# A change to a kernel

A Trainium2 kernel in raw Bass. Each change is traced through the code before it is run; then its result is given, and at the end why.

## The inputs

From the reference program:

~~~python
kernel_name = 'mk_flamingo_gated_d2_seqx_r4_8d3de0'
~~~

The reference program's inputs, by name, type and shape:

~~~text
x: float32 [16, 256, 256]
ctx_1024: float32 [16, 256, 256]
g_xattn: float32 [2]
g_ffn: float32 [2]
L0_xattn_Wq: float32 [256, 256]
L0_xattn_Wk: float32 [256, 256]
L0_xattn_Wv: float32 [256, 256]
L0_ffn_gate_w: float32 [32, 256]
L0_ffn_e_bias: float32 [32]
L0_ffn_up_w: float32 [32, 128, 256]
L0_ffn_down_w: float32 [32, 256, 128]
L0_ffn_shared_up_w: float32 [512, 256]
L0_ffn_shared_down_w: float32 [256, 512]
L1_xattn_wq: float32 [256, 256]
L1_xattn_bq: float32 [256]
L1_xattn_wk: float32 [256, 256]
L1_xattn_bk: float32 [256]
L1_xattn_wv: float32 [256, 256]
L1_xattn_bv: float32 [256]
L1_xattn_wo: float32 [256, 256]
L1_xattn_bo: float32 [256]
L1_ffn_W_fc: float32 [1024, 256]
L1_ffn_W_proj: float32 [256, 1024]
~~~

## The kernel

This version passes the check below. Parts that the changes do not touch are left out, as marked.

~~~python
from contextlib import ExitStack
import numpy as np
import concourse.bass as bass
from concourse import mybir
F32 = mybir.dt.float32
F16 = mybir.dt.float16
ALU = mybir.AluOpType
ACT = mybir.ActivationFunctionType
AX_X = mybir.AxisListType.X
P = 128
NB, SEQ, D = 16, 256, 256
DT = D // P
PAIR = 2
# ... lines 14 to 22 left out
HEADS, HD = 16, 16
# ... lines 24 to 29 left out
SM = 16.0
# ... lines 31 to 34 left out
    at = 0
# ... lines 36 to 57 left out
        self.sem = sem
# ... lines 59 to 61 left out
def wait(eng, sem, value):
    if not isinstance(value, int) or value > 0:
        eng.wait_ge(sem, value)
class Banks:
# ... lines 66 to 76 left out
    def wait_free(self, eng, g, step):
        wait(eng, self.reader(step), self.read_at(g, step, 0))
    def wait_full(self, eng, g, step):
        eng.wait_ge(self.full, self.full_at(g, step))
    def wait_read(self, eng, g, step):
        eng.wait_ge(self.reader(step), self.read_at(g, step))
# ... lines 83 to 109 left out
def build(nc, x, ctx, gates, weights0, weights1, consts, ebias, bqk, bv, bo, x_mid, den_mid, out):
    with ExitStack() as whole:
        sem = lambda name: whole.enter_context(nc.semaphore(name))
# ... lines 113 to 207 left out
        with ExitStack() as first:
# ... lines 209 to 262 left out
            preset = sem("a_preset")
# ... lines 264 to 402 left out
            def moments_of(dve, sig, src):
                for tt in range(TT):
                    nc.vector.bn_stats(stats[:, tt, :], src[:, tt, :])
                dve.drain()
                for tt in range(TT):
                    nc.vector.bn_aggr(moments[:, tt, :], stats[:, tt, :])
                dve.drain()
# ... lines 410 to 492 left out
            def router(dve, g):
                V = nc.vector
                def done(ins):
                    dve.drain()
                yield
                ring.wait_read(dve, g, "logits_t")
                done(V.tensor_scalar(expo[:, :, :], expo[:, :, :], 1.0, None, ALU.add))
                done(V.reciprocal(score[:, :, :], expo[:, :, :]))
                done(V.tensor_tensor(biased[:, :, :], score[:, :, :],
# ... lines 502 to 504 left out
                V.tensor_tensor(pair_hi[:, :, :], four[:, :, 0:2], four[:, :, 2:4], ALU.max)
                done(V.tensor_tensor(pair_lo[:, :, :], four[:, :, 0:2], four[:, :, 2:4], ALU.min))
                V.tensor_tensor(best[:, 0, :], pair_hi[:, :, 0], pair_hi[:, :, 1], ALU.max)
                V.tensor_tensor(best[:, 1, :], pair_hi[:, :, 0], pair_hi[:, :, 1], ALU.min)
                done(V.tensor_tensor(best[:, 2, :], pair_lo[:, :, 0], pair_lo[:, :, 1], ALU.max))
                done(V.tensor_tensor(best[:, 1, :], best[:, 1, :], best[:, 2, :], ALU.max))
                done(V.tensor_tensor(g_pad[:, :, 0:EXPERT_GROUPS], best[:, 0, :].rearrange("p (t g) -> p t g", t=TT),
                                     best[:, 1, :].rearrange("p (t g) -> p t g", t=TT), ALU.add))
                yield
                for tt in range(TT):
                    ins = V.max(top8[:, tt, :], g_pad[:, tt, :])
                done(ins)
                for tt in range(TT):
                    ins = V.match_replace(g_out[:, tt, :], top8[:, tt, :], g_pad[:, tt, :], -BIG)
                done(ins)
                yield
                done(V.tensor_scalar(g_mask[:, :, :], g_out[:, :, 0:EXPERT_GROUPS], -BIG, None, ALU.is_equal))
                for tt in range(TT):
                    ins = V.tensor_tensor(e_pad[:, tt, 0:EXPERTS].rearrange("p (g f) -> p g f", f=4),
# ... lines 524 to 527 left out
                for tt in range(TT):
                    ins = V.max(top8[:, tt, :], e_pad[:, tt, :])
                done(ins)
                for tt in range(TT):
                    ins = V.match_replace(e_out[:, tt, :], top8[:, tt, :], e_pad[:, tt, :], -BIG)
                done(ins)
                yield
                done(V.scalar_tensor_tensor(out=chosen[:, :, :], in0=e_out[:, :, 0:EXPERTS], scalar=-BIG,
                                            in1=score[:, :, :], op0=ALU.is_equal, op1=ALU.mult))
                done(V.tensor_reduce(total[:, :], chosen[:, :, :], AX_X, ALU.add))
                done(V.tensor_scalar(total[:, :], total[:, :], 1e-20, None, ALU.add))
                done(V.reciprocal(total[:, :], total[:, :]))
                V.scalar_tensor_tensor(out=combine[:, :, :], in0=chosen[:, :, :], scalar=ROUTED_SCALE,
# ... lines 541 to 668 left out
            def both(eng, attend, experts, beside_last=lambda eng: iter(())):
                for _ in attend(eng, 0, 0):
                    pass
                with eng.Fori(0, GROUPS // 2 - 1) as i:
                    for j in range(2):
                        run(experts(eng, i, j), attend(eng, i + j, 1 - j))
                last = GROUPS // 2 - 1
                run(experts(eng, last, 0), attend(eng, last, 1))
                run(experts(eng, last, 1), beside_last(eng))
# ... lines 678 to 691 left out
            def _(pe):
                pe.wait_ge(preset, 1)
# ... lines 694 to 698 left out
            def _(dve):
# ... lines 700 to 702 left out
                nc.vector.memset(e_pad[:, :, EXPERTS:], BIG).then_inc(preset, 1)
                dve.wait_ge(preset, 1)
# ... lines 705 to 714 left out
        with ExitStack() as second:
# ... lines 716 to 718 left out
            xn = sb("xn1", [P, TT, D], to=second)
            stats = sb("stats1", [P, TT, 6], to=second)
            moments = sb("moments1", [P, TT, 2], to=second)
            var_eps = sb("var_eps1", [P, TT], to=second)
            rstd = sb("rstd1", [P, TT], to=second)
            xt_hi, xt_lo = (sb(f"xt1_{n}", [P, DT, T], F16, second) for n in ("hi", "lo"))
            ct_hi, ct_lo = (sb(f"ct1_{n}", [P, DT, T], F16, second) for n in ("hi", "lo"))
            qk = sb("qk", [P, 2, T], to=second)
            qk_hi, qk_lo = ([sb(f"qk_{n}{p}", [P, 4, T], F16, second) for p in range(2)] for n in ("hi", "lo"))
            v_one = [sb(f"v_one{p}", [P, TT, HEADS, 2 * HD], to=second) for p in range(2)]
            q_stack, k_stack = ([sb(f"{n}_stack{b}", [P, HEADS, SEQ], F16, second) for b in range(PAIR)] for n in "qk")
            row_max = sb("row_max", [P, 2, HEADS], to=second)
            max_hi, max_lo = (sb(f"max_{n}", [HEADS, SEQ], F16, second) for n in ("hi", "lo"))
            NPR = 4
            prob = sb("prob", [P, NPR, 2, SEQ], to=second)
            mixed = sb("mixed", [P, 2, 2 * SEQ], to=second)
            den = sb("den_rows", [P, 4 * 4 * SEQ // P], to=second)
            den_inv = sb("den_inv", [P, 4 * 4 * SEQ // P], to=second)
            inverse = sb("inverse", [P, 2, 2 * SEQ], to=second)
            att = sb("att", [P, 2, 2 * SEQ], to=second)
            att_hi, att_lo = (sb(f"att_{n}", [P, 4, SEQ], F16, second) for n in ("hi", "lo"))
            proj = sb("proj", [P, 2, D], to=second)
            xf_hi, xf_lo = (sb(f"xf1_{n}", [P, DT, T], F16, second) for n in ("hi", "lo"))
            relu = sb("relu1", [P, 2, T], to=second)
            hid = sb("hid1", [P, 2, T], to=second)
            hid_hi, hid_lo = (sb(f"hid1_{n}", [P, 2, T], F16, second) for n in ("hi", "lo"))
            drive, leak, spike, spikes = (sb(n, [P, TT * D], to=second) for n in ("drive", "leak", "spike", "spikes"))
            mem = [sb(f"mem{k}", [P, TT * D], to=second) for k in range(2)]
            acc, ubank = psum[0:2], psum[2]
            heads = range(HEADS)
            ROW = HEADS + 5
            SLOTS = PAIR * ROW
            MAX = tuple(b * ROW for b in range(PAIR))
            TURN = tuple(b * ROW + HEADS for b in range(PAIR))
            MIX_LAG = 2
            firsts = Banks(psum[3:5], sem("b_first_full"), [sem(f"b_first_read{b}") for b in range(2)],
                           [s for b in range(PAIR) for s in (*(f"{b}max{h}" for h in heads), f"{b}turn")])
            seconds = Banks(psum[5:6], sem("b_second_full"), [sem("b_second_read")],
                            [f"{b}exp{h}" for b in range(PAIR) for h in heads])
            FRONT = {s: 2 + 2 * n for n, s in enumerate(("ctx0", "ctx1", "k0", "k1", "x0", "x1", "q0", "q1", "v0", "v1"))}
            front = Banks(psum[6:7], sem("b_front_full"), [sem("b_front_read")], list(FRONT))
            MIXED = tuple((b + 2) * ROW for b in range(PAIR))
            DIVIDE = (MIXED[0] + 5, MIXED[1] + 6)
            WO = (DIVIDE[1] - 1, DIVIDE[1] + 3)
            NORM, F_AT, UP_AT, UP_STEP, DOWN_LAG = WO[1] + 2, WO[1] + 5, WO[1] + 9, 4, 6
            DRIVE_AT = UP_AT + UP_STEP * (FC - 1) + DOWN_LAG + 1
            FIRE_STEP = 3
            def fire_slot(k, c):
                return DRIVE_AT + 4 + FIRE_STEP * (2 * (k - 2) + c) // 2
            FIRED_AT = fire_slot(STEPS, 1) + 2
            tail = Banks(psum[7:8], sem("b_tail_full"), [sem("b_tail_read")],
                         ["wo0", "wo1", "f0", "f1"] + [f"up{f}" for f in range(FC)])
            TAIL_TURNS = (FIRED_AT + 1) // SLOTS
            x_in, ctx_in, res_in, x_out = (sem(f"b_{n}") for n in ("x_in", "ctx_in", "res_in", "x_out"))
            norm = Signal(sem("b_norm"), ["var0", "xn0"])
            norm_f = Signal(sem("b_norm_f"), ["var0", "xn0"])
            rsqrt, rsqrt_f = Signal(sem("b_rsqrt"), ["0"]), Signal(sem("b_rsqrt_f"), ["0"])
            front_hi = Signal(sem("b_front_hi"), ["ctx0", "ctx1", "k0", "k1", "x0", "x1", "q0", "q1"])
            front_lo = Signal(sem("b_front_lo"), ["k0", "k1", "q0", "q1"])
            values = Signal(sem("b_values"), range(TT))
            stacked = [sem(f"b_stacked{b}") for b in range(PAIR)]
            STACKED = 6 * 16
            max_high = Signal(sem("b_max_high"), ["0max", "1max"])
            max_stacked = sem("b_max_stacked")
            mixing = Signal(sem("b_mixing"), [f"{b}head{h}" for b in range(PAIR) for h in heads])
            mix_read = Signal(sem("b_mix_read"), [f"{b}{n}" for b in range(PAIR) for n in range(2)])
            den_in, den_saved, inverse_in = sem("b_den_in"), sem("b_den_saved"), sem("b_inverse_in")
            inverted = Signal(sem("b_inverted"), range(PAIR))
            att_done = Signal(sem("b_att_done"), range(PAIR))
            att_high = Signal(sem("b_att_high"), range(PAIR))
            att_low = Signal(sem("b_att_low"), range(PAIR))
            x_mixed = Signal(sem("b_x_mixed"), range(PAIR))
            tail_hi = Signal(sem("b_tail_hi"), ["f0", "f1"])
            hid_done = Signal(sem("b_hid_done"), range(FC))
            hid_hi_done = Signal(sem("b_hid_hi_done"), range(FC))
            hid_lo_done = Signal(sem("b_hid_lo_done"), range(FC))
            down_done = Signal(sem("b_down_done"), range(FC))
            driven = Signal(sem("b_driven"), range(2))
            potential = Signal(sem("b_potential"), [(k, c) for k in range(2, STEPS + 1) for c in range(2)])
# ... lines 798 to 804 stand in the diff
                           hid_lo_done, down_done, driven, potential, over, counted, fired)
# ... lines 806 to 812 stand in the diff
                    if exists(g + 1):
# ... lines 814 to 819 stand in the diff
                    for k in range(TAIL_TURNS, TAIL_TURNS + 2):
                        beside(i * 2 + k, k % 2)
                for g in range(GROUPS - 1, GROUPS + TAIL_TURNS):
                    beside(g, g % 2)
            def in_turn(turn, steps):
                for slot, work, *args in sorted(steps, key=lambda s: s[0]):
                    if slot // SLOTS == turn:
                        yield slot % SLOTS
                        work(*args)
            def load(sp, g):
                sp.dma_start(ctx_tok[:, :, :], ctx[g]).then_inc(ctx_in, 16)
                sp.dma_start(x_tok[:, :, :], x_mid[g]).then_inc(x_in, 16)
            def stack(sp, g, p, b):
                for stack, first_tile, roles in ((k_stack, 0, (qk_hi, qk_hi, qk_lo)), (q_stack, 2, (qk_hi, qk_lo, qk_hi))):
                    for r, part in enumerate(roles):
                        sp.dma_start(stack[b][r * HD:(r + 1) * HD, :, :],
                                     part[p][:, first_tile:first_tile + 2, b * SEQ:(b + 1) * SEQ]).then_inc(stacked[b], 16)
            def stack_max(sp, g, b):
                firsts.wait_read(sp, g, f"{b}turn")
                sp.dma_start(q_stack[b][96:97, :, :], max_hi[:, :]).then_inc(max_stacked, 16)
                sp.dma_start(q_stack[b][97:98, :, :], max_lo[:, :]).then_inc(max_stacked, 16)
            def invert(sp, g, b):
                n = g * PAIR + b + 1
                sp.wait_ge(mix_read.sem, mix_read.at(g, f"{b}1"))
                sp.dma_start(den[:, :], mixed[HD:HD + 97:32, :, :]).then_inc(den_in, 16)
                sp.wait_ge(inverted.sem, inverted.at(g, b))
                sp.dma_start(den_mid[b].rearrange("c (r k) -> (c r) k", k=den.shape[1]), den_inv[:, :]).then_inc(den_saved, 16)
                sp.wait_ge(den_saved, 16 * n)
                for c in range(4):
                    sp.dma_start(inverse[32 * c:32 * c + 32, :, :].rearrange("p n q -> p (n q)"),
                                 den_mid[b, c].partition_broadcast(32)).then_inc(inverse_in, 16)
# ... lines 851 to 857 stand in the diff
                        sp.sem_inc(passed, 1)
                        seconds.wait_full(sp, g - 1, f"{b}exp{HEADS - 1}")
                    stack(sp, g, p, b)
                def beside(g, p):
                    if exists(g - 1):
                        stack_max(sp, g - 1, 0)
                    if exists(g + 1):
                        sp.wait_ge(norm.sem, norm.at(g, "xn0"))
                        sp.sem_inc(passed, 1)
                        front.wait_full(sp, g, "ctx1")
                        load(sp, g + 1)
                    if exists(g - 2):
                        invert(sp, g - 2, 1)
                    if exists(g):
                        stacks(g, p, 0)
                    if exists(g - 1):
                        stack_max(sp, g - 1, 1)
                        invert(sp, g - 1, 0)
                    if exists(g):
                        stacks(g, p, 1)
                for g in range(TAIL_TURNS):
                    beside(g, g % 2)
                with sp.Fori(0, (GROUPS - 1 - TAIL_TURNS) // 2) as i:
                    for k in range(TAIL_TURNS, TAIL_TURNS + 2):
                        beside(i * 2 + k, k % 2)
                for g in range(GROUPS - 1, GROUPS + 3):
                    beside(g, g % 2)
                sp.wait_ge(x_out, HEAD + 16 * GROUPS)
            def front_pe(pe, g, p):
                def fill(step):
                    front.wait_free(pe, g, step)
                    return front.bank(step)
                for dt in range(DT):
                    yield FRONT[f"ctx{dt}"]
                    if dt == 0:
                        pe.wait_ge(ctx_in, 16 * (g + 1))
                    transposes(pe, fill(f"ctx{dt}"), ctx_tok, dt).then_inc(front.full, 1)
                def project(s, a_hi, a_lo, src):
                    for m in range(2):
                        yield FRONT[f"{s}{m}"]
                        b = fill(f"{s}{m}")
                        front.wait_read(pe, g, f"{src}1")
                        product(pe, b[:, :], [(weight(w_hi, f"w{s}1", dt * D + m * P, P),
                                               weight(w_lo, f"w{s}1", dt * D + m * P, P),
                                               a_hi[:, dt, :], a_lo[:, dt, :]) for dt in range(DT)]) \
                            .then_inc(front.full, 1)
                yield from project("k", ct_hi, ct_lo, "ctx")
                for dt in range(DT):
                    yield FRONT[f"x{dt}"]
                    pe.wait_ge(norm.sem, norm.at(g, "xn0"))
                    transposes(pe, fill(f"x{dt}"), xn, dt).then_inc(front.full, 1)
                yield from project("q", xt_hi, xt_lo, "x")
                for n in range(2):
                    yield FRONT[f"v{n}"]
                    b = fill(f"v{n}")
                    for half in range(2):
                        tt = 2 * n + half
                        mm = product(pe, b[:, half * D:(half + 1) * D],
                                     [(ct_hi[:, dt, tt * P:(tt + 1) * P], ct_lo[:, dt, tt * P:(tt + 1) * P],
                                       weight(w_hi, "wv1", dt * D, D), weight(w_lo, "wv1", dt * D, D))
                                      for dt in range(DT)])
                    mm.then_inc(front.full, 1)
            def attention_pe(pe, g, p):
                def maxima(b, h):
                    if h == 0:
                        pe.wait_ge(stacked[b], (g + 1) * STACKED)
                    firsts.wait_free(pe, g, f"{b}max{h}")
                    bank = firsts.bank(f"{b}max{h}")
                    for qt in range(2):
                        mm = pe.matmul(bank[:, qt * SEQ:(qt + 1) * SEQ], q_stack[b][0:96, h, qt * P:(qt + 1) * P],
                                       k_stack[b][0:96, h, :], start=True, stop=True)
                    mm.then_inc(firsts.full, 1)
                def turn(b):
                    for h in (HEADS - 2, HEADS - 1):
                        firsts.wait_read(pe, g, f"{b}max{h}")
                    bank = firsts.bank(f"{b}turn")
                    for qt in range(2):
                        mm = pe.transpose(bank[0:HEADS, qt * P:(qt + 1) * P], row_max[:, qt, :], ident)
                    mm.then_inc(firsts.full, 1)
                def scores(g, b, h):
                    if h == 0:
                        pe.wait_ge(max_stacked, (g * PAIR + b + 1) * 32)
                    seconds.wait_free(pe, g, f"{b}exp{h}")
                    bank = seconds.bank(f"{b}exp{h}")
                    for kt in range(2):
                        mm = pe.matmul(bank[:, kt * SEQ:(kt + 1) * SEQ], k_stack[b][0:98, h, kt * P:(kt + 1) * P],
                                       q_stack[b][0:98, h, :], start=True, stop=True)
                    mm.then_inc(seconds.full, 1)
                def mix(g, p, b, h):
                    n, half, c = h // 8, (h // 4) % 2, h % 4
                    if h == 0:
                        pe.wait_ge(values.sem, values.at(g, 2 * b + 1))
                    if h % 8 == 0:
                        pe.wait_ge(mix_read.sem, mix_read.at(g, f"{b}{n}") - 1)
                    seconds.wait_read(pe, g, f"{b}exp{h}")
                    for kt in range(2):
                        mm = pe.matmul(ubank[32 * c:32 * c + 32, half * SEQ:(half + 1) * SEQ],
                                       v_one[p][:, 2 * b + kt, h, :], prob[:, h % NPR, kt, :],
                                       start=kt == 0, stop=kt == 1, tile_position=(0, 32 * c))
                    mm.then_inc(mixing.sem, 1)
                for s in range(SLOTS):
                    b, h = divmod(s, ROW)
                    before = (g, p, 0) if b == 1 else (g - 1, 1 - p, 1)
                    if exists(before[0]) and h in heads:
                        scores(before[0], before[2], h)
                    if exists(before[0]) and h - MIX_LAG in heads:
                        mix(*before, h - MIX_LAG)
                    if exists(g) and h in heads:
                        maxima(b, h)
                    if exists(g) and h == HEADS:
                        turn(b)
                    yield
            def project_out(pe, g, b):
                tail.wait_free(pe, g, f"wo{b}")
                pe.wait_ge(att_low.sem, att_low.at(g, b))
                for qt in range(2):
                    mm = product(pe, tail.bank(f"wo{b}")[:, qt * D:(qt + 1) * D],
                                 [(att_hi[:, n, qt * P:(qt + 1) * P], att_lo[:, n, qt * P:(qt + 1) * P],
                                   weight(w_hi, "wo", n * D, D), weight(w_lo, "wo", n * D, D)) for n in range(4)])
                mm.then_inc(tail.full, 1)
            def tail_pe(pe, g, p, turn):
                def turn_f(dt):
                    if dt == 0:
                        pe.wait_ge(norm_f.sem, norm_f.at(g, "xn0"))
                    tail.wait_free(pe, g, f"f{dt}")
                    transposes(pe, tail.bank(f"f{dt}"), xn, dt).then_inc(tail.full, 1)
                def up(f):
                    tail.wait_free(pe, g, f"up{f}")
                    product(pe, tail.bank(f"up{f}")[:, :],
                            [(weight(w_hi, "fc", (f * DT + dt) * P, P), weight(w_lo, "fc", (f * DT + dt) * P, P),
                              xf_hi[:, dt, :], xf_lo[:, dt, :]) for dt in range(DT)]).then_inc(tail.full, 1)
                def down(f):
                    if f == 0:
                        pe.wait_ge(driven.sem, driven.at(g, 1) - 2)
                    pe.wait_ge(hid_lo_done.sem, hid_lo_done.at(g, f))
                    for tt in range(TT):
                        hi, lo = (h[:, f % 2, tt * P:(tt + 1) * P] for h in (hid_hi, hid_lo))
                        for n, (a, b) in enumerate(parts3(hi, lo, weight(w_hi, "proj", f * D, D),
                                                          weight(w_lo, "proj", f * D, D))):
                            mm = pe.matmul(acc[tt // 2][:, (tt % 2) * D:(tt % 2 + 1) * D], a, b,
                                           start=f == 0 and n == 0 and tt % 2 == 0,
                                           stop=f == FC - 1 and n == 2, skip_group_check=True)
                    mm.then_inc(down_done.sem, 1)
                yield from in_turn(turn, [(WO[b], project_out, pe, g, b) for b in range(PAIR)]
                                   + [(F_AT + 2 * dt, turn_f, dt) for dt in range(DT)]
                                   + [(UP_AT + UP_STEP * f, up, f) for f in range(FC)]
# ... lines 1004 to 1011 stand in the diff
                    front.wait_full(act, g, step)
                    nc.scalar.activation(hi, front.bank(step)[:, :], ACT.Copy, scale=SX).then_inc(front_hi.sem, 1)
                def biased(first, s, n):
                    for m in range(2):
                        yield FRONT[f"{s}{m}"]
                        front.wait_full(act, g, f"{s}{m}")
                        nc.scalar.activation(qk[:, m, :], front.bank(f"{s}{m}")[:, :], ACT.Identity,
                                             bias=bias_qk[:, n + m:n + m + 1], scale=1 / (SX * SW)) \
                          .then_inc(front.reader(f"{s}{m}"), 1)
                        front.wait_read(act, g, f"{s}{m}")
                        if s == "k":
                            for st in stacked:
                                wait(act, st, (g - 1) * STACKED)
                        nc.scalar.activation(qk_hi[p][:, first + m, :], qk[:, m, :], ACT.Copy).then_inc(front_hi.sem, 1)
                for dt in range(DT):
                    yield from high(f"ctx{dt}", ct_hi[:, dt, :])
                yield from biased(0, "k", 2)
                for dt in range(DT):
                    yield from high(f"x{dt}", xt_hi[:, dt, :])
                yield from biased(2, "q", 0)
            def attention_act(act, g, p):
                def evacuate(g, b, n):
                    act.wait_ge(mixing.sem, mixing.at(g, f"{b}head{8 * n + 7}"))
                    act.wait_ge(att_done.sem, att_done.at(g, b) - 1)
                    nc.scalar.activation(mixed[:, n, :], ubank[:, :], ACT.Copy).then_inc(mix_read.sem, 1)
                for s in range(SLOTS):
                    b, h = divmod(s, ROW)
                    gb, bb = (g, 0) if b == 1 else (g - 1, 1)
                    if exists(gb):
                        for n in range(2):
                            if h == MIX_LAG + 8 * (n + 1):
                                evacuate(gb, bb, n)
                        if h in heads:
                            seconds.wait_full(act, gb, f"{bb}exp{h}")
                            act.wait_ge(mixing.sem, mixing.at(gb, f"{bb}head{h}") - NPR)
                            nc.scalar.activation(prob[:, h % NPR, :, :], seconds.bank(f"{bb}exp{h}")[:, :],
                                                 ACT.Exp, scale=float(HD) ** -0.5) \
                              .then_inc(seconds.reader(f"{bb}exp{h}"), 1)
                    if exists(g) and h == HEADS:
                        firsts.wait_full(act, g, f"{b}turn")
                        wait(act, max_stacked, (g * PAIR + b) * 32)
                        nc.scalar.activation(max_hi[:, :], firsts.bank(f"{b}turn")[0:HEADS, 0:SEQ], ACT.Copy,
                                             scale=-1 / SM).then_inc(max_high.sem, 1)
                    yield
            def tail_act(act, g, p, turn):
                def high_att(b):
                    act.wait_ge(att_done.sem, att_done.at(g, b))
                    nc.scalar.activation(att_hi[:, :, :], att[:, :, :], ACT.Copy).then_inc(att_high.sem, 1)
                def high_f(dt):
                    tail.wait_full(act, g, f"f{dt}")
                    nc.scalar.activation(xf_hi[:, dt, :], tail.bank(f"f{dt}")[:, :], ACT.Copy, scale=SX) \
                      .then_inc(tail_hi.sem, 1)
                def rectify(f):
                    tail.wait_full(act, g, f"up{f}")
                    act.wait_ge(hid_done.sem, hid_done.at(g, f) - 2)
                    nc.scalar.activation(relu[:, f % 2, :], tail.bank(f"up{f}")[:, :], ACT.Relu,
                                         scale=SF ** 0.5 / (SX * SW)).then_inc(tail.reader(f"up{f}"), 1)
                def high(f):
                    act.wait_ge(hid_done.sem, hid_done.at(g, f))
                    act.wait_ge(down_done.sem, down_done.at(g, f) - 2)
                    nc.scalar.activation(hid_hi[:, f % 2, :], hid[:, f % 2, :], ACT.Copy).then_inc(hid_hi_done.sem, 1)
                def drive_out():
                    act.wait_ge(down_done.sem, down_done.at(g, FC - 1))
                    act.wait_ge(fired.sem, fired.at(g, 0) - 1)
                    for n in range(2):
                        nc.scalar.activation(drive[:, n * 2 * D:(n + 1) * 2 * D], acc[n][:, :], ACT.Copy,
                                             scale=1 / (SW * SF)).then_inc(driven.sem, 1)
                def square(f):
                    tail.wait_read(act, g, f"up{f}")
                    act.wait_ge(hid_lo_done.sem, hid_lo_done.at(g, f) - 2)
                    nc.scalar.activation(hid[:, f % 2, :], relu[:, f % 2, :], ACT.Square).then_inc(hid_done.sem, 1)
                def load_x():
                    wait(act, x_out, HEAD + 16 * (g - 1))
                    act.dma_start(x_res[p][:, :, :], x_mid[g]).then_inc(res_in, 16)
                def store_x():
                    act.wait_ge(fired.sem, fired.at(g, 0))
                    act.dma_start(out[g], x_res[p][:, :, :]).then_inc(x_out, 16)
                yield from in_turn(turn, [(WO[0] - 3, load_x), (FIRED_AT + 1, store_x)]
# ... lines 1090 to 1096 left out
            def _(act):
                groups(act, front_act, attention_act, tail_act)
            V = nc.vector
            def front_dve(dve, g, p):
# ... lines 1101 to 1103 left out
                def low_qk(first, s):
                    for m in range(2):
                        yield FRONT[f"{s}{m}"] + 1
                        dve.wait_ge(front_hi.sem, front_hi.at(g, f"{s}{m}"))
                        V.tensor_tensor(qk_lo[p][:, first + m, :], qk[:, m, :], qk_hi[p][:, first + m, :], ALU.subtract) \
# ... lines 1109 to 1120 left out
                for n in range(2):
# ... lines 1122 to 1125 left out
                    for half in range(2):
                        ins = V.scalar_tensor_tensor(
                            out=v_one[p][:, 2 * n + half, :, 0:HD],
                            in0=front.bank(f"v{n}")[:, half * D:(half + 1) * D].rearrange("p (h d) -> p h d", h=HEADS),
                            scalar=1 / (SX * SW), in1=bias_v[:, :].rearrange("p (h d) -> p h d", h=HEADS),
                            op0=ALU.mult, op1=ALU.add).then_inc(values.sem, 1)
                    dve.wait_ge(values.sem, values.at(g, 2 * n + 1))
                    dve.sem_inc(front.reader(f"v{n}"), 1)
            def attention_dve(dve, g, p):
                for s in range(SLOTS):
                    b, h = divmod(s, ROW)
                    if exists(g) and h in heads:
                        firsts.wait_full(dve, g, f"{b}max{h}")
                        V.tensor_reduce(row_max[:, :, h], firsts.bank(f"{b}max{h}")[:, :].rearrange("p (q k) -> p q k", q=2),
                                        AX_X, ALU.max).then_inc(firsts.reader(f"{b}max{h}"), 1)
                    if exists(g) and h == HEADS:
                        low_of_bank(dve, firsts, max_high, g, f"{b}turn", f"{b}max", max_hi[:, :], max_lo[:, :],
                                    -1 / SM, cols=slice(0, SEQ), rows=slice(0, HEADS))
                    yield
            def tail_dve(dve, g, p, turn):
                xs = x_res[p][:, :, :].rearrange("p t d -> p (t d)")
                def invert(b):
                    dve.wait_ge(den_in, 16 * (g * PAIR + b + 1))
                    V.reciprocal(den_inv[:, :], den[:, :]).then_inc(inverted.sem, 1)
                def divide(b):
                    dve.wait_ge(inverse_in, 64 * (g * PAIR + b + 1))
                    dve.wait_ge(att_low.sem, att_low.at(g, b) - 1)
                    V.tensor_tensor(att[:, :, :], mixed[:, :, :], inverse[:, :, :], ALU.mult).then_inc(att_done.sem, 1)
                def low_att(b):
                    dve.wait_ge(att_high.sem, att_high.at(g, b))
                    V.tensor_tensor(att_lo[:, :, :].rearrange("p n q -> p (n q)"), att[:, :, :].rearrange("p n q -> p (n q)"),
                                    att_hi[:, :, :].rearrange("p n q -> p (n q)"), ALU.subtract).then_inc(att_low.sem, 1)
                def add_attention(b):
                    tail.wait_full(dve, g, f"wo{b}")
                    V.scalar_tensor_tensor(out=proj[:, :, :], in0=tail.bank(f"wo{b}")[:, :].rearrange("p (q d) -> p q d", q=2),
                                           scalar=1 / SW, in1=bias_o[:, :].unsqueeze(1).to_broadcast([P, 2, D]),
                                           op0=ALU.mult, op1=ALU.add).then_inc(tail.reader(f"wo{b}"), 1)
                    tail.wait_read(dve, g, f"wo{b}")
                    if b == 0:
                        dve.wait_ge(res_in, 16 * (g + 1))
                    rows = x_res[p][:, 2 * b:2 * b + 2, :]
                    V.scalar_tensor_tensor(out=rows, in0=proj[:, :, :], scalar=step_of[:, 2:3], in1=rows,
                                           op0=ALU.mult, op1=ALU.add).then_inc(x_mixed.sem, 1)
                def moments_f():
                    dve.wait_ge(x_mixed.sem, x_mixed.at(g, 1))
                    moments_of(dve, norm_f, x_res[p])
                def low_f(dt):
                    low_of_bank(dve, tail, tail_hi, g, f"f{dt}", f"f{dt}", xf_hi[:, dt, :], xf_lo[:, dt, :], SX)
                def low_hid(f):
                    dve.wait_ge(hid_hi_done.sem, hid_hi_done.at(g, f))
                    V.tensor_tensor(hid_lo[:, f % 2, :], hid[:, f % 2, :], hid_hi[:, f % 2, :], ALU.subtract) \
                     .then_inc(hid_lo_done.sem, 1)
                def integrate(k, c):
                    if k == 2:
                        dve.wait_ge(driven.sem, driven.at(g, c))
                    else:
                        dve.wait_ge(potential.sem, potential.at(g, (k - 1, c)))
                    cols = slice(c * 2 * D, (c + 1) * 2 * D)
                    before = drive if k == 2 else mem[(k - 1) % 2]
                    V.scalar_tensor_tensor(out=leak[:, cols], in0=before[:, cols], scalar=BETA, in1=drive[:, cols],
                                           op0=ALU.mult, op1=ALU.add)
                    dve.drain()
                    if k > 3:
                        dve.wait_ge(counted.sem, counted.at(g, (k - 2, c)))
                    V.scalar_tensor_tensor(out=mem[k % 2][:, cols], in0=before[:, cols], scalar=THRESHOLD,
                                           in1=leak[:, cols], op0=ALU.is_gt, op1=ALU.subtract, reverse1=True) \
                     .then_inc(potential.sem, 1)
                def add_spikes():
                    dve.wait_ge(counted.sem, counted.at(g, (STEPS, 1)))
                    V.scalar_tensor_tensor(out=xs, in0=spikes[:, :], scalar=step_of[:, 3:4], in1=xs,
                                           op0=ALU.mult, op1=ALU.add).then_inc(fired.sem, 1)
                yield from in_turn(turn, [(WO[b] + 1, add_attention, b) for b in range(PAIR)]
                                   + [(MIXED[b] + b, invert, b) for b in range(PAIR)]
                                   + [(DIVIDE[b], divide, b) for b in range(PAIR)]
                                   + [(DIVIDE[b] + 2, low_att, b) for b in range(PAIR)]
                                   + [(NORM, moments_f), (NORM + 1, normalise, dve, norm_f, 0, rsqrt_f, g, x_res[p])]
                                   + [(F_AT + 2 * dt + 1, low_f, dt) for dt in range(DT)]
                                   + [(UP_AT + UP_STEP * f + 3, low_hid, f) for f in range(FC)]
                                   + [(fire_slot(k, c), integrate, k, c) for k in range(2, STEPS + 1) for c in range(2)]
# ... lines 1205 to 1219 stand in the diff
            def front_pool(pool, g, p):
                yield FRONT["k0"]
                power(pool, norm, rsqrt, g)
            def tail_pool(pool, g, p, turn):
                def count(k, c):
                    cols = slice(c * 2 * D, (c + 1) * 2 * D)
                    if k == 1:
                        pool.wait_ge(driven.sem, driven.at(g, c))
                        pool.sem_inc(pool_passed, 1)
                        pool.wait_ge(fired.sem, fired.at(g, 0) - 1)
                        pool.sem_inc(pool_passed, 1)
                        nc.gpsimd.tensor_scalar(spikes[:, cols], drive[:, cols], THRESHOLD, None, ALU.is_gt) \
                          .then_inc(counted.sem, 1)
                    else:
                        pool.wait_ge(counted.sem, counted.at(g, (k - 1, c)))
                        pool.sem_inc(pool_passed, 1)
                        pool.wait_ge(potential.sem, potential.at(g, (k, c)))
                        pool.sem_inc(pool_passed, 1)
                        nc.gpsimd.tensor_scalar(spike[:, cols], mem[k % 2][:, cols], THRESHOLD, None, ALU.is_gt) \
                          .then_inc(over.sem, 1)
                        pool.wait_ge(over.sem, over.at(g, (k, c)))
                        nc.gpsimd.tensor_tensor(spikes[:, cols], spikes[:, cols], spike[:, cols], ALU.add) \
                          .then_inc(counted.sem, 1)
                yield from in_turn(turn, [(NORM, power, pool, norm_f, rsqrt_f, g)]
                                   + [(DRIVE_AT + 1, count, 1, c) for c in range(2)]
                                   + [(fire_slot(k, c), count, k, c) for k in range(2, STEPS + 1) for c in range(2)])
            @block.gpsimd
            def _(pool):
                for s in heads_start:
# ... lines 1249 to 1256 stand in the diff
    from concourse.bass_utils import run_bass_kernel_spmd as _run
    a = {k: np.asarray(v) for k, v in inputs.items()}
    def tokens(v):
        return np.ascontiguousarray(v.reshape(GROUPS, TT, P, D).transpose(0, 2, 1, 3))
    def rows(w, cols=None):
        w = w if cols is None else w[:, cols]
        return w.reshape(DT, P, -1).transpose(1, 0, 2).reshape(P, -1)
    def up(w):
        return w.reshape(-1, P, DT, P).transpose(3, 0, 2, 1).reshape(P, -1)
    def down(w):
        return w.reshape(D, -1, P).transpose(2, 1, 0).reshape(P, -1)
    halves = np.concatenate([np.arange(0, D, 2), np.arange(1, D, 2)])
    by_place = np.arange(D).reshape(HEADS // 2, 2, HD).transpose(1, 2, 0).reshape(D)
    wo = a["L1_xattn_wo"].reshape(4, 4, HD, D).transpose(1, 2, 0, 3)
    wo_rows = np.zeros((4, 2 * HD, 4, D), np.float32)
    wo_rows[:, :HD] = wo
    packed = (
        [rows(a["L0_xattn_Wq"], halves), rows(a["L0_xattn_Wk"], halves), rows(a["L0_xattn_Wv"]),
         rows(a["L0_ffn_gate_w"].T),
         up(np.concatenate([a["L0_ffn_up_w"].reshape(EXPERTS * P, D), a["L0_ffn_shared_up_w"]])),
         a["L0_ffn_down_w"].transpose(2, 0, 1).reshape(P, -1), down(a["L0_ffn_shared_down_w"])],
        [rows(a["L1_xattn_wq"], by_place), rows(a["L1_xattn_wk"], by_place), rows(a["L1_xattn_wv"]),
         wo_rows.reshape(P, 4 * D), up(a["L1_ffn_W_fc"]), down(a["L1_ffn_W_proj"])],
    )
    for ws, n in zip(packed, WCOLS):
        ws.append(np.zeros((P, n - sum(w.shape[1] for w in ws)), np.float32))
    bqk = np.stack([a[n][by_place].reshape(2, P) for n in ("L1_xattn_bq", "L1_xattn_bk")]).reshape(4, P).T
    arrays = {
        "x": tokens(a["x"]), "ctx": tokens(a["ctx_1024"]),
        "gates": np.stack([a["g_xattn"], a["g_ffn"]], axis=1).reshape(4),
        "weights0": np.concatenate(packed[0], axis=1), "weights1": np.concatenate(packed[1], axis=1),
        "consts": constants(),
        "ebias": a["L0_ffn_e_bias"], "bqk": bqk, "bv": a["L1_xattn_bv"], "bo": a["L1_xattn_bo"],
    }
    arrays = {f"in_{k}": np.ascontiguousarray(v) for k, v in arrays.items()}
    nc = _bacc.Bacc("TRN2", target_bir_lowering=False, num_devices=1)
    aps = [nc.dram_tensor(k, v.shape, F32, kind="ExternalInput").ap() for k, v in arrays.items()]
    x_mid = nc.dram_tensor("x_mid", (GROUPS, P, TT, D), F32, kind="Internal").ap()
    out = nc.dram_tensor("out_x", (GROUPS, P, TT, D), F32, kind="ExternalOutput").ap()
    den_mid = nc.dram_tensor("den_mid", (PAIR, 4, 4 * SEQ), F32, kind="Internal").ap()
    build(nc, *aps, x_mid, den_mid, out)
    r = _run(nc, [arrays], core_ids=[0])
    got = r.results[0]["out_x"]
    return got.reshape(GROUPS, P, TT, D).transpose(0, 2, 1, 3).reshape(NB, SEQ, D)
~~~

## The check

Each version is built for the chip and then run in the instruction-level simulator with its race detector on. The run must end, and the outputs must be finite and agree with the reference within bounds. A version can fail by a data race, a semaphore race, a deadlock, NaN or inf, wrong values, a read of memory that it has not written, or a refusal by the build. The simulator fills memory that was never written with NaN and refuses most reads of bytes that still belong to an earlier tile.

## Change 1, to the kernel above

~~~diff
--- before.py
+++ after.py
@@ -798,7 +798,7 @@
             over = Signal(sem("b_over"), [(k, c) for k in range(2, STEPS + 1) for c in range(2)])
             counted = Signal(sem("b_counted"), [(k, c) for k in range(1, STEPS + 1) for c in range(2)])
             fired = Signal(sem("b_fired"), [0])
-            preset = sem("b_preset")
+            zeroed, preset = sem("b_zeroed"), sem("b_preset")
             passed, pool_passed = sem("b_passed"), sem("b_pool_passed")
             heads_start = (norm, norm_f, rsqrt, rsqrt_f, front_hi, front_lo, values, max_high, mixing, mix_read,
                            inverted, att_done, att_high, att_low, x_mixed, tail_hi, hid_done, hid_hi_done,
@@ -806,7 +806,7 @@
             block = second.enter_context(nc.Block())
             def exists(g, first=0):
                 return not isinstance(g, int) or first <= g < GROUPS
-            def groups(eng, front_of, attention_of, tail_of):
+            def groups(eng, front_of, attention_of, tail_of, before_attention=lambda: None):
                 def beside(g, p):
                     sides = [tail_of(eng, g - turn, (p + turn) % 2, turn)
                              for turn in range(TAIL_TURNS, 0, -1) if exists(g - turn)]
@@ -814,6 +814,7 @@
                         sides.append(front_of(eng, g + 1, 1 - p))
                     run(attention_of(eng, g, p), *sides)
                 run(iter(()), front_of(eng, 0, 0))
+                before_attention()
                 for g in range(TAIL_TURNS):
                     beside(g, g % 2)
                 with eng.Fori(0, (GROUPS - 1 - TAIL_TURNS) // 2) as i:
@@ -851,7 +852,7 @@
             @block.sync
             def _(sp):
                 load(sp, 0)
-                sp.wait_ge(preset, 1 + PAIR)
+                sp.wait_ge(zeroed, 4)
                 def stacks(g, p, b):
                     sp.wait_ge(front_lo.sem, front_lo.at(g, "q1"))
                     if exists(g - 1):
@@ -1004,8 +1005,7 @@
                                    + [(UP_AT + UP_STEP * f + DOWN_LAG, down, f) for f in range(FC)])
             @block.tensor
             def _(pe):
-                pe.wait_ge(preset, 1 + PAIR)
-                groups(pe, front_pe, attention_pe, tail_pe)
+                groups(pe, front_pe, attention_pe, tail_pe, lambda: pe.wait_ge(preset, 3))
             def front_act(act, g, p):
                 def high(step, hi):
                     yield FRONT[step]
@@ -1205,15 +1205,14 @@
                                    + [(FIRED_AT, add_spikes)])
             @block.vector
             def _(dve):
-                for t in k_stack:
-                    V.memset(t[:, :, :].bitcast(F32), 0.0)
-                dve.drain()
-                for t in k_stack:
-                    V.memset(t[96:98, :, :], SM)
                 for t in v_one:
                     ins = V.memset(t[:, :, :, HD:], 1.0)
                 ins.then_inc(preset, 1)
-                groups(dve, front_dve, attention_dve, tail_dve)
+                def set_ones():
+                    dve.wait_ge(zeroed, 4)
+                    for t in k_stack:
+                        V.memset(t[96:98, :, :], SM).then_inc(preset, 1)
+                groups(dve, front_dve, attention_dve, tail_dve, set_ones)
             def power(pool, sig, rs, g):
                 pool.wait_ge(sig.sem, sig.at(g, "var0"))
                 nc.gpsimd.tensor_tensor(rstd[:, :], var_eps[:, :], minus_half[:, :], ALU.pow).then_inc(rs.sem, 1)
@@ -1249,8 +1248,9 @@
                     pool.sem_inc(s.sem, HEAD)
                 for s in (*firsts.read, *seconds.read, *front.read, *tail.read, x_out):
                     pool.sem_inc(s, HEAD)
-                for t in q_stack:
-                    nc.gpsimd.memset(t[:, :, :].bitcast(F32), 0.0).then_inc(preset, 1)
+                for t in (*q_stack, *k_stack):
+                    nc.gpsimd.memset(t[:, :, :].bitcast(F32), 0.0).then_inc(zeroed, 1)
+                pool.wait_ge(zeroed, 4)
                 groups(pool, front_pool, lambda pool, g, p: iter(range(SLOTS)), tail_pool)
 def kernel(**inputs):
     import concourse.bacc as _bacc
~~~

### Trace

1. Inventory, in diff order.
- Semaphore `zeroed` joins `preset`.
- `groups` gains `before_attention`, a no-op by default, called after `front_of(eng, 0, 0)` and before the first `beside`.
- SP waits `zeroed >= 4` in place of `preset >= 1 + PAIR`, that is 3.
- PE loses its wait at the start and passes a callback that waits `preset >= 3`.
- DVE loses the two full `k_stack` memsets and a drain. The memsets of `k_stack[96:98]` move into `set_ones`, behind `zeroed >= 4`, each with an increment of `preset`.
- Pool zeroes `q_stack` and `k_stack`, increments `zeroed` once per memset, then waits for 4.

2. Counts. `for t in (*q_stack, *k_stack)` has 2 + 2 tiles, so `zeroed` ends at exactly 4, all from Pool. SP, DVE and Pool all wait for the total, so no subset of increments can meet the wait. `preset` gets 1 from `ins.then_inc(preset, 1)` on the second `v_one` memset and 2 from `V.memset(t[96:98, :, :], SM).then_inc(preset, 1)`. The total is 3, all from DVE, and PE waits for 3. Both are exact, and no printed line of the second block raises either one further.

3. Write order inside `k_stack`. Pool writes all 128 partitions, then DVE writes 96:98. Could the zeros land after the SM values? `dve.wait_ge(zeroed, 4)` stands in front, and the increments are attached to the memsets. The Trainium skill's GPSIMD reference says that a Pool write completes when the data has landed in SBUF on all eight cores. The SM values are therefore last.

4. SP against the zeros. `stack` writes rows `r * HD:(r + 1) * HD` for r = 0..5, so 0:96, of `k_stack[b]` and `q_stack[b]`. `stack_max` writes `q_stack` rows 96 and 97. All these DMAs follow `sp.wait_ge(zeroed, 4)` on SP. `load(sp, 0)` comes before it but touches only `ctx_tok` and `x_tok`. SP against DVE's SM write: partitions 0:96 against 96:98 of `k_stack`, with the same columns but disjoint partitions. SP no longer waits for DVE's memsets, and no SP line touches `k_stack` at 96 or above, so nothing overlaps.

5. PE readers of the stacks. `maxima` reads `k_stack[b][0:96]` after `stacked[b] >= STACKED`, with 6 DMAs of 16 giving 96. `scores` reads `k_stack[b][0:98]`. Rows 96:98 need DVE's write. Every `scores` lies in `attention_pe`, reached only through `beside`, and `before_attention()` runs first, so `preset >= 3` covers both tiles. `mix` reads `v_one[p]` with its ones in columns HD:, covered by the same wait. In group 0 with b = 0, `before` is (-1, ...), so `exists` is false; the first `scores` is at slot 21 of `beside(0, 0)`, well after the wait.

6. PE's front now runs before `preset`. Does it read anything the old wait protected? `front_pe` uses `ctx_tok` (behind `ctx_in`), `xn` (behind `norm`), `ct_*` and `xt_*` (behind `front.wait_read`) and weights. It uses no stack and no `v_one`. The printed DVE body of this block prepares no weights either. The lines that fill `w_hi` and `w_lo` are left out, but the old removed wait covered only the printed memsets and Pool's work.

7. The old wait also put PE behind Pool's `HEAD` increments. Can PE or its consumers now run ahead of them? PE's first real step is `fill("ctx0")`, calling `front.wait_free`, a wait on `front.reader(step)`. Pool raises that semaphore by `HEAD` in `for s in (*firsts.read, *seconds.read, *front.read, *tail.read, x_out)`. The body of `read_at` is left out; since Pool starts the semaphore at `HEAD`, its values are naturally offset by `HEAD`. With that, the wait needs the Pool increment, and no ACT or DVE increment of `front.read` can exist before PE has filled the bank. Pool had by then raised every member of `heads_start`, in program order. The increments that follow (`tail.read`, `x_out`) are first waited on in tail turns.

8. Correction to the scope of step 7: the attention phase has a second, stronger chain. Pool's `HEAD` increments precede its memsets, those give `zeroed = 4`, DVE then gives `preset = 3`, and PE waits. Thus `firsts`, `seconds` and `tail` are covered whatever `read_at` is.

9. `norm` gets DVE increments that no DVE wait before `groups` orders against Pool's `HEAD`. The diff does not alter that: DVE never waited for Pool before `groups`. A wait for `norm.at(0, "xn0")` is on the offset total and needs both contributions in either order. PE meets it only at x0, after ctx0.

10. Deadlock. Pool's memsets wait on nothing, so `zeroed` reaches 4. Pool then enters `front_pool` and serves `power`. DVE's `front_dve(0)` needs `rsqrt` (Pool), `front.full` (PE) and `front_hi` (ACT), while PE's front no longer needs DVE's `preset`. DVE ends front 0, finds `zeroed` at 4 and writes SM; PE continues. Nothing in front 0 needs SP beyond `load(sp, 0)`, which is issued before its wait. In `front_act`, `wait(act, st, (g - 1) * STACKED)` is negative for g = 0 and skipped. No cycle exists.

11. `v_one` on DVE. The memset takes HD:, `front_dve` writes 0:HD. These are disjoint columns, and no PE read comes before `preset` reaches 3. The removed drain separated two overlapping `k_stack` writes on DVE; only one of them remains there, so it orders nothing now.

12. Legality. `t[:, :, :].bitcast(F32)` of [128, 16, 256] F16 gives 128 words per head, the same form as `q_stack` on Pool. It is SBUF, so Pool may write it. `V.memset(t[96:98, :, :], SM)` starts at partition 96 as before. No tile is added. The closures capture `pe` and `dve` and are called with no argument; ACT and Pool take the default. `groups` calls the callback once, outside `Fori`, so the constant thresholds are sound.

13. Later trips. `set_ones` does not repeat; rows 96:98 of `k_stack` are never rewritten, since `stack` stops at 96. A middle group and the last one read the same SM values.

14. Weighing. The riskiest new access is DVE's write of `k_stack[96:98]` between Pool's zeros and PE's `scores`; `dve.wait_ge(zeroed, 4)` and the PE callback `pe.wait_ge(preset, 3)` close both sides. The remaining doubt is PE's early front against the `HEAD` increments, where the formula is unseen but `front.wait_free` is expected to close it. The forecast is a pass.

Verdict before the run: it passes the check (chance of passing: 90 in 100).

### Result

The version passed the check.

## Why change 1 passed

A near version failed with a data race:

~~~text
RaceCondition: Serialization hazard (Pool instruction with Q7 core 0 writing SBUF partitions 96-111 then Pool instruction with Q7 core 6 writing SBUF partitions 96-111): the earlier instruction is Pool instruction #347 and engine Pool is only synchronized with Pool instructions through #345 when the current instruction issues; two Q7 cores both reading, or both writing, the same 16 SBUF partitions at the same time can corrupt data and hang the Pool engine (seen on trn2 hardware). Make the Pool engine wait for the earlier instruction's completion before it issues the current one.
Earlier instruction:
[cut]
~~~

From that version to this one:

~~~diff
--- before.py
+++ after.py
@@ -1209,5 +1209,9 @@
                     ins = V.memset(t[:, :, :, HD:], 1.0)
                 ins.then_inc(preset, 1)
-                groups(dve, front_dve, attention_dve, tail_dve)
+                def set_ones():
+                    dve.wait_ge(zeroed, 4)
+                    for t in k_stack:
+                        V.memset(t[96:98, :, :], SM).then_inc(preset, 1)
+                groups(dve, front_dve, attention_dve, tail_dve, set_ones)
             def power(pool, sig, rs, g):
                 pool.wait_ge(sig.sem, sig.at(g, "var0"))
@@ -1248,6 +1252,4 @@
                     nc.gpsimd.memset(t[:, :, :].bitcast(F32), 0.0).then_inc(zeroed, 1)
                 pool.wait_ge(zeroed, 4)
-                for t in k_stack:
-                    nc.gpsimd.memset(t[96:98, :, :], SM).then_inc(preset, 1)
                 groups(pool, front_pool, lambda pool, g, p: iter(range(SLOTS)), tail_pool)
 def kernel(**inputs):
~~~

The riskiest part is the write of `k_stack` rows 96:98 after Pool has zeroed the whole tile. It needs three things: the zeros landed first, PE waiting for the result, and no two Q7 cores writing the same partitions without a wait or an explicit drain between them. `dve.wait_ge(zeroed, 4)` gives the first, and PE's `pe.wait_ge(preset, 3)` the second.

The near version failed on the third. There Pool itself issued `nc.gpsimd.memset(t[96:98, :, :], SM)`, starting at partition 96, so its core 0 served partitions 96-111. In a Pool instruction that starts at partition 0, core 6 serves them. The message names that pair of cores and says Pool was synchronized only through #345, while the earlier instruction was #347. After those memsets Pool waited for no `preset`. The later instruction is cut; it is likely `power`, which writes `rstd[:, :]` after a wait on `norm` alone.

The deciding rule comes from the message: two cores must not both write the same 16 partitions without a wait for completion between them. The passing version moves the SM memsets to DVE, which has no Q7 cores. The printed Pool compute operands then all start at partition 0, so each core keeps its own partitions. The kernel before the change also wrote these rows on DVE.

On a chip. No chip run of this version is shown, and a pass in the simulator leaves that open.

The trace in hindsight. The forecast was right. Steps 3 and 5 decided it: zeros before SM values, and SM values before `scores`.

Step 4 is false: "for r = 0..5, so 0:96". Each `roles` tuple has three entries, so r = 0..2 and the rows are 0:48. Step 13 repeats it: "`stack` stops at 96"; it stops at 48. Rows 48:96, read by `maxima`, hold Pool's zeros, covered through SP's `zeroed` wait.

Step 7 is false in "PE's first real step is `fill("ctx0")`": `pe.wait_ge(ctx_in, 16 * (g + 1))` comes first.

No step asked which Q7 core serves partition 96, the near version's fault. Step 7 rested on the left-out `read_at`, step 6 on left-out weight loading; the pass settles both doubts for the simulator.

To carry over. When small memsets starting at a nonzero partition move onto Pool, or off it, count the Q7 cores from each operand's start partition and look for a completion wait before the next Pool instruction on those partitions.
